# A change to a kernel

A Trainium2 kernel in Tile for eight cores. Each change is traced through the code before it is run; then its result is given, and at the end why.

## The inputs

From the reference program:

~~~python
kernel_name = 'mk_seq_preln_d1_jaxref_r8_90a8a0'
~~~

The reference program's inputs, by name, type and shape, before any split over the cores:

~~~text
L0_attn_hidden_states: bfloat16 [4, 512, 512]
L0_attn_Wq: bfloat16 [4096, 512]
L0_attn_Wk: bfloat16 [1024, 512]
L0_attn_Wv: bfloat16 [1024, 512]
L0_attn_Wo: bfloat16 [512, 4096]
L0_attn_Wg: bfloat16 [4096, 512]
L0_attn_Win: bfloat16 [32, 512]
L0_attn_dt_bias: bfloat16 [32]
L0_attn_A_log_bias: bfloat16 [32]
L0_attn_gnorm_w: bfloat16 [128]
L0_ffn_W: bfloat16 [512, 512]
L0_ffn_b: bfloat16 [512]
L0_ffn_Wq: bfloat16 [256, 512]
L0_ffn_Wk: bfloat16 [256, 512]
L0_ffn_A: bfloat16 [8, 16, 512]
L0_ffn_Bm: bfloat16 [8, 512, 16]
~~~

## The kernel

This version passes the check below.

~~~python
import numpy as np
import concourse.bass as bass
from concourse import mybir
from contextlib import ExitStack
F32 = mybir.dt.float32
BF = mybir.dt.bfloat16
FH = mybir.dt.float16
AF = mybir.ActivationFunctionType
OP = mybir.AluOpType
AX = mybir.AxisListType
GROUPS = [list(range(8))]
RANK = ("core_a", "core_b", "hbm")
NLE = "natural_log_exp_and_others"
def input_shard_spec():
    return {
        "L0_attn_hidden_states": (None, RANK, None),
        "L0_attn_Wq": (RANK, None),
        "L0_attn_Wk": (RANK, None),
        "L0_attn_Wv": (RANK, None),
        "L0_attn_Wg": (RANK, None),
        "L0_attn_Wo": (None, RANK),
        "L0_attn_Win": (RANK, None),
        "L0_attn_dt_bias": (RANK,),
        "L0_attn_A_log_bias": (RANK,),
        "L0_ffn_W": (RANK, None),
        "L0_ffn_Wq": (RANK, None),
        "L0_ffn_Wk": (RANK, None),
        "L0_ffn_A": (RANK, None, None),
        "L0_ffn_Bm": (RANK, None, None),
    }
def _bf16(a):
    import ml_dtypes
    return np.ascontiguousarray(a).astype(ml_dtypes.bfloat16)
def _tables():
    l = np.arange(512, dtype=np.float32)
    inv = (1.0 / 10000.0 ** (np.arange(0, 128, 2, dtype=np.float32) / 128)).astype(np.float32)
    ang = (inv[:, None] * l[None, :]).astype(np.float32)
    cos = np.concatenate([np.cos(ang), np.cos(ang)], 0)
    sin = np.concatenate([-np.sin(ang), np.sin(ang)], 0)
    rope = np.stack([cos, sin], 1).astype(np.float16)
    eye = np.eye(128, dtype=np.float32)
    one = np.ones((128, 128), np.float32)
    tri = np.triu(one)
    low = np.tril(one, -1)
    f32 = np.stack([eye, tri, low, one, -tri], 1)
    sel = np.tile(np.tile(np.eye(16, dtype=np.float32), (8, 1))[:, None, None, :], (1, 4, 4, 1))
    sel *= np.eye(4, dtype=np.float32)[None, :, :, None]
    bft = _bf16(np.concatenate([eye, one / 128, sel.reshape(128, 256)], 1))
    k = np.arange(64)
    j = np.arange(128)
    dl = np.ones((80, 256), np.float16)
    dl[:64, :128] = np.minimum(j, 64)[None, :] == k[:, None] + 1
    dl[:64, 128:] = j[None, :] - 64 == k[:, None]
    dr = np.zeros((80, 4, 128), np.float16)
    dr[:64, :, :64] = np.where(k[:, None] + 1 > k[None, :], -60000.0, 0.0)[:, None, :]
    dr[:64, :, 64:] = np.where(k[:, None] > k[None, :], -60000.0, 0.0)[:, None, :]
    for s in range(2):
        for h in range(4):
            dr[72 + s * 4 + h, h] = 1.0
    dtab = np.concatenate([dl, dr.reshape(80, 512)], 1)
    return rope, f32, bft, eye.astype(np.float16), dtab
def kernel(tc, ins, outs):
    nc = tc.nc
    ins = {k: v[tuple(slice(None) for _ in v.shape)] for k, v in ins.items()}
    E_ = mybir.EngineType
    with tc.manual_schedule(engines={E_.PE, E_.Activation, E_.DVE, E_.SP, E_.Pool}):
        _body(tc, nc, ins, outs[0])
def _body(tc, nc, ins, out):
    x = ins["L0_attn_hidden_states"]
    rope_np, f32_np, bft_np, eyeh_np, dt_np = _tables()
    rope_d = nc.inline_tensor(rope_np, name="ropetab")
    f_d = nc.inline_tensor(f32_np, name="f32tab")
    b_d = nc.inline_tensor(bft_np, name="bftab")
    h_d = nc.inline_tensor(eyeh_np, name="eyeh")
    d_d = nc.inline_tensor(dt_np, name="decaytab")
    def act(o, i, f, **kw):
        return nc.scalar.activation(out=o, in_=i, func=f, **kw)
    tt = nc.vector.tensor_tensor
    mm = nc.tensor.matmul
    NG = dict(skip_group_check=True)
    with ExitStack() as es:
        const = es.enter_context(tc.sbuf_pool(name="const", bufs=1))
        big = es.enter_context(tc.sbuf_pool(name="big", bufs=1))
        work = es.enter_context(tc.sbuf_pool(name="work", bufs=2))
        dram = es.enter_context(tc.tile_pool(name="dram", bufs=1, space=bass.MemoryType.DRAM))
        ps = es.enter_context(tc.psum_pool(name="ps", bufs=1))
        BANKS = {"A": 3, "py": 2, "pm": 3}
        def psum(tag, shape, dt=F32, name="pt"):
            return ps.tile(shape, dt, name=name, tag=tag, bufs=BANKS[tag])
        esA = ExitStack()
        pa = esA.enter_context(tc.sbuf_pool(name="phaseA", bufs=1))
        nc.scalar.preload_act_table_set(NLE)
        xo = [big.tile([128, 512], BF, name=f"xo{p}") for p in range(2)]
        for p in range(2):
            nc.sync.dma_start(out=xo[p][:], in_=x[2 * p : 2 * p + 2].rearrange("b q c -> (b q) c"))
        eyeh = const.tile([128, 128], FH, name="eyeh")
        nc.scalar.dma_start(out=eyeh[:], in_=h_d[:])
        ct = const.tile([128, 512], BF, name="ct")
        nc.sync.dma_start(out=ct[:], in_=b_d[:])
        ident = ct[:, 0:128]
        ones_m = ct[:, 128:256]
        sel = ct[:, 256:512].rearrange("p (t q) -> p t q", t=4)
        wraw = big.tile([128, 16, 512], BF, name="wraw", tag="E")
        wq, wg, wkv = wraw[:, 0:4, :], wraw[:, 4:8, :], wraw[:, 12:14, :]
        win = pa.tile([4, 512], BF, name="win")
        nc.sync.dma_start(out=wkv[:, 0, :], in_=ins["L0_attn_Wk"])
        nc.sync.dma_start(out=wkv[:, 1, :], in_=ins["L0_attn_Wv"])
        nc.sync.dma_start(out=win[:], in_=ins["L0_attn_Win"])
        nc.sync.dma_start(out=wq, in_=ins["L0_attn_Wq"].rearrange("(t p) c -> p t c", p=128))
        cs = const.tile([128, 2, 512], FH, name="cs")
        nc.sync.dma_start(out=cs[:], in_=rope_d[:])
        sm = const.tile([128, 8], BF, name="sm")
        nc.gpsimd.dma_start(out=sm[:, 0:4], in_=ins["L0_attn_dt_bias"].unsqueeze(0).to_broadcast([128, 4]))
        nc.gpsimd.dma_start(out=sm[:, 4:8], in_=ins["L0_attn_A_log_bias"].unsqueeze(0).to_broadcast([128, 4]))
        gnb = const.tile([128, 1], BF, name="gnb")
        nc.gpsimd.dma_start(out=gnb[:], in_=ins["L0_attn_gnorm_w"].unsqueeze(1))
        ft = const.tile([128, 5, 128], F32, name="ft")
        LW = pa.tile([80, 16, 256], FH, name="LW")
        BD = pa.tile([80, 16, 512], FH, name="BD")
        fa = pa.tile([16, 512], BF, name="fa")
        fb = pa.tile([128, 4, 16], BF, name="fb")
        biasr = const.tile([1, 512], BF, name="biasr")
        def late_loads():
            q = nc.gpsimd
            wraw2 = pa.tile([128, 8, 512], BF, name="wraw2", tag="xv")
            wo, fl = wraw2[:, 0:4, :], wraw2[:, 4, :]
            q.dma_start(out=wo, in_=ins["L0_attn_Wo"].rearrange("(t p) c -> p t c", p=128))
            q.dma_start(out=fl[0:64], in_=ins["L0_ffn_W"])
            q.dma_start(out=fl[64:96], in_=ins["L0_ffn_Wq"])
            q.dma_start(out=fl[96:128], in_=ins["L0_ffn_Wk"])
            q.dma_start(out=fa[:], in_=ins["L0_ffn_A"].rearrange("e r c -> (e r) c"))
            q.dma_start(out=fb[:], in_=ins["L0_ffn_Bm"].rearrange("e (t p) r -> p (e t) r", p=128))
            q.dma_start(out=biasr[:], in_=ins["L0_ffn_b"].unsqueeze(0))
            return wo, fl
        eps = const.tile([128, 1], F32, name="eps")
        nc.vector.memset(eps[:], 1e-5)
        one1 = const.tile([128, 1], F32, name="one1")
        nc.vector.memset(one1[:], 1.0)
        def ln_stats(src, n=128):
            st = work.tile([n, 6], F32, name="st")
            mv = work.tile([n, 2], F32, name="mv")
            nc.vector.bn_stats(out=st[:], in_=src)
            nc.vector.bn_aggr(out=mv[:], in_=st[:])
            lv = work.tile([n, 1], F32, name="lv")
            act(lv[:], mv[:, 1:2], AF.Ln, bias=eps[0:n, 0:1])
            rs = work.tile([n, 1], F32, name="rs")
            act(rs[:], lv[:], AF.Exp, scale=-0.5)
            return mv, rs
        def ln_apply(src, dst, mv, rs):
            nc.vector.tensor_scalar(
                out=dst, in0=src, scalar1=mv[:, 0:1], scalar2=rs[:, 0:1], op0=OP.subtract, op1=OP.mult
            )
        xb = [big.tile([128, 8, 256], FH, name=f"xb{b}") for b in range(4)]
        lns = [ln_stats(xo[p][:]) for p in range(2)]
        snds = []
        def send_prep(p):
            xn = work.tile([128, 512], FH, name="xn")
            ln_apply(xo[p][:], xn[:], *lns[p])
            pt = psum("A", [128, 4, 128], FH, name="pxt")
            for kt in range(4):
                nc.tensor.transpose(out=pt[:, kt, :], in_=xn[:, kt * 128 : kt * 128 + 128], identity=eyeh[:])
            for b2 in range(2):
                snd = work.tile([128, 4, 64], FH, name="snd", bufs=4)
                nc.vector.tensor_copy(out=snd[:], in_=pt[:, :, 64 * b2 : 64 * b2 + 64])
                snds.append(snd)
        def bcasts(items):
            with tc.collective(
                replica_groups=GROUPS, shared_outs=[d for d, _, _ in items], sems=len(items)
            ) as cc:
                incs = [
                    cc.remote_dma_broadcast_einops(d, s_, remote_sem=sem, repeat=pat)
                    for (d, s_, pat), sem in zip(items, cc.sems)
                ]
                for (d, _, _), sem, inc in zip(items, cc.sems, incs):
                    cc.wait_inc(sem, inc, acquire=[d])
        send_prep(0)
        send_prep(1)
        bcasts([(xb[b][:], snds[b][:].rearrange("p k q -> p (k q)"), "R p f -> S p R f") for b in range(4)])
        nc.gpsimd.dma_start(out=ft[:], in_=f_d[:])
        nc.gpsimd.dma_start(out=LW[:], in_=d_d[:, 0:256].unsqueeze(1).to_broadcast([80, 16, 256]))
        nc.gpsimd.dma_start(out=BD[:], in_=d_d[:, 256:768].unsqueeze(1).to_broadcast([80, 16, 512]))
        nc.gpsimd.dma_start(out=wg, in_=ins["L0_attn_Wg"].rearrange("(t p) c -> p t c", p=128))
        def xT(b, kt):
            return xb[b][:, :, kt * 64 : kt * 64 + 64]
        wqT = big.tile([128, 4, 512], BF, name="wqT")
        wgT = big.tile([128, 4, 512], BF, name="wgT")
        wkT = big.tile([128, 4, 128], BF, name="wkT")
        wvT = big.tile([128, 4, 132], BF, name="wvT")
        woT = big.tile([128, 4, 512], BF, name="woT")
        gnw = const.tile([128, 1], F32, name="gnw")
        one_r = const.tile([1, 128], BF, name="one_r")
        nc.vector.memset(one_r[:], 1.0)
        mhalf = const.tile([128, 4], F32, name="mhalf")
        nc.vector.memset(mhalf[:], -0.5)
        def tr4(srcs, n=128, rows=128):
            p = psum("A", [n, 4, rows], BF, name="pw")
            for j, s in enumerate(srcs):
                nc.tensor.transpose(out=p[:, j, :], in_=s, identity=ct[0:rows, 0:rows])
            return p
        def kts(s):
            return [s[:, kt * 128 : kt * 128 + 128] for kt in range(4)]
        nc.vector.tensor_copy(out=wkT[:], in_=tr4(kts(wkv[:, 0, :]))[:])
        nc.vector.tensor_copy(out=wvT[:, :, 0:128], in_=tr4(kts(wkv[:, 1, :]))[:])
        nc.vector.tensor_copy(out=wvT[:, :, 128:132], in_=tr4(kts(win[:]), rows=4)[:])
        def wq_tr(kt):
            p = tr4([wq[:, t, kt * 128 : kt * 128 + 128] for t in range(4)])
            d = wqT[:, kt, :].rearrange("p (a b) -> p a b", a=4)
            if kt % 2:
                nc.vector.tensor_copy(out=d, in_=p[:])
            else:
                nc.scalar.copy(out=d, in_=p[:])
        nc.vector.tensor_copy(out=gnw[:], in_=gnb[:])
        def wg_tr(kt):
            p = tr4([wg[:, t, kt * 128 : kt * 128 + 128] for t in range(4)])
            nc.scalar.copy(out=wgT[:, kt, :].rearrange("p (a b) -> p a b", a=4), in_=p[:])
        def wo_tr(h):
            p = tr4([wo[:, t, h * 128 : h * 128 + 128] for t in range(4)])
            act(woT[:, h, :].rearrange("p (a b) -> p a b", a=4), p[:], AF.Copy, scale=gnw[:, 0:1])
        fs = pa.tile([128, 4, 144], BF, name="fs")
        fbs = pa.tile([16, 512], BF, name="fbs")
        fwT = big.tile([128, 8, 576], BF, name="fwT")
        bmT = big.tile([128, 512], BF, name="bmT")
        def ffn_tr():
            nc.scalar.copy(out=fs[:, :, 0:128], in_=tr4(kts(fl))[:])
            nc.scalar.copy(out=fs[:, :, 128:144], in_=tr4(kts(fa[:]), rows=16)[:])
            nc.scalar.copy(
                out=fbs[:], in_=tr4([fb[:, t, :] for t in range(4)], n=16)[:].rearrange("p a b -> p (a b)")
            )
        qT = big.tile([128, 4, 4, 512], FH, name="qT")
        kT = big.tile([128, 4, 512], FH, name="kT")
        vsb = big.tile([128, 16, 128], BF, name="vsb")
        ktok = big.tile([128, 16, 128], FH, name="ktok")
        dz = const.tile([128, 16, 4], F32, name="dz")
        def mm4(p, lts, b):
            for kt in range(4):
                mm(p, lhsT=lts(kt), rhs=xT(b, kt), start=kt == 0, stop=kt == 3)
        def swap(raw, n):
            swp = pa.tile([128, 4, 512], FH, name="swp", bufs=2)
            nc.sync.dma_start(out=swp[0:64, 0:n], in_=raw[64:128, 0:n])
            nc.sync.dma_start(out=swp[64:128, 0:n], in_=raw[0:64, 0:n])
            return swp
        def rope(dst, raw, swp, n):
            tt(out=dst, in0=raw[:, 0:n], in1=cs[:, 0:1, :].to_broadcast([128, n, 512]), op=OP.mult)
            yield
            tt(out=swp[:, 0:n], in0=swp[:, 0:n], in1=cs[:, 1:2, :].to_broadcast([128, n, 512]), op=OP.mult)
            tt(out=dst, in0=dst, in1=swp[:, 0:n], op=OP.add)
            yield
        def k_proj(b, raw):
            p = psum("A", [128, 512], name="pk")
            mm4(p[:], lambda kt: wkT[:, kt, :], b)
            nc.scalar.copy(out=raw[:, b % 2, :], in_=p[:])
        def v_proj(b, xvf):
            for t2 in range(2):
                p = psum("A", [128, 2, 132], name="pv")
                for u in range(2):
                    t = 2 * t2 + u
                    for kt in range(4):
                        mm(
                            p[:, u, :], lhsT=xvf[:, kt, 128 * t : 128 * t + 128], rhs=wvT[:, kt, :],
                            start=kt == 0, stop=kt == 3,
                        )
                c = 4 * b + 2 * t2
                nc.vector.tensor_copy(out=dz[:, c : c + 2, :], in_=p[:, :, 128:132])
                nc.scalar.copy(out=vsb[:, c : c + 2, :], in_=p[:, :, 0:128])
        def k_tok(b):
            p = psum("A", [128, 4, 128], FH, name="pkt")
            for t in range(4):
                nc.tensor.transpose(out=p[:, t, :], in_=kT[:, b, t * 128 : t * 128 + 128], identity=eyeh[:])
            nc.vector.tensor_copy(out=ktok[:, 4 * b : 4 * b + 4, :], in_=p[:])
        ea = const.tile([128, 4], F32, name="ea")
        act(ea[:], sm[:, 4:8], AF.Exp)
        kropes = []
        for pr in range(2):
            raw = pa.tile([128, 4, 512], FH, name="raw", bufs=2)
            xvw = pa.tile([128, 2, 4, 512], FH, name="xv")
            for b in (2 * pr, 2 * pr + 1):
                nc.vector.tensor_copy(
                    out=xvw[:, b % 2].rearrange("p k (r q) -> p k r q", q=64),
                    in_=xb[b][:].rearrange("p r (k q) -> p k r q", q=64),
                )
                k_proj(b, raw)
                v_proj(b, xvw[:, b % 2])
                wq_tr(b)
            swp = swap(raw, 2)
            r = rope(kT[:, 2 * pr : 2 * pr + 2, :], raw, swp, 2)
            next(r)
            kropes.append(r)
        raws = {}
        def q_proj(b, hs):
            if b not in raws:
                raws[b] = pa.tile([128, 4, 512], FH, name="raw", bufs=2)
            for h in hs:
                p = psum("A", [128, 512], name="pq")
                mm4(p[:], lambda kt: wqT[:, kt, h * 128 : h * 128 + 128], b)
                nc.scalar.copy(out=raws[b][:, h, :], in_=p[:])
        gsd = dram.tile([2, 16, 4, 3, 128], FH, name="gsd")
        egd = dram.tile([16, 4, 128], FH, name="egd")
        eG = big.tile([128, 16, 512], FH, name="eG", tag="eG")
        wdec = const.tile([128, 16, 4], F32, name="wdec")
        dec = const.tile([128, 16, 4], F32, name="dec")
        def c64(name):
            return pa.tile([128, 16, 4], F32, name=name)
        def decays():
            z = c64("z")
            tt(out=z[:], in0=dz[:], in1=sm[:, 0:4].unsqueeze(1).to_broadcast([128, 16, 4]), op=OP.add)
            az = c64("az")
            nc.vector.scalar_tensor_tensor(out=az[:], in0=z[:], scalar=-1.0, in1=z[:], op0=OP.mult, op1=OP.min)
            ez = c64("ez")
            act(ez[:], az[:], AF.Exp)
            lz = c64("lz")
            act(lz[:], ez[:], AF.Ln, bias=one1[:, 0:1])
            yield
            dt = c64("dt")
            nc.vector.scalar_tensor_tensor(out=dt[:], in0=z[:], scalar=0.0, in1=lz[:], op0=OP.max, op1=OP.add)
            dtc = c64("dtc")
            nc.vector.tensor_scalar_max(out=dtc[:], in0=dt[:], scalar1=1e-19)
            l3 = pa.tile([128, 2, 64], F32, name="l3")
            act(l3[:], dtc[:].rearrange("p a b -> p (a b)").unsqueeze(1).to_broadcast([128, 2, 64]), AF.Ln)
            g = c64("g")
            nc.vector.scalar_tensor_tensor(
                out=g[:], in0=dt[:], scalar=-1.0, in1=ea[:].unsqueeze(1).to_broadcast([128, 16, 4]),
                op0=OP.mult, op1=OP.mult,
            )
            g3 = pa.tile([128, 2, 64], F32, name="g3")
            nc.vector.tensor_scalar_max(
                out=g3[:], in0=g[:].rearrange("p a b -> p (a b)").unsqueeze(1).to_broadcast([128, 2, 64]), scalar1=-200.0
            )
            yield
            g3f = g3[:].rearrange("p a b -> p (a b)")
            l3f = l3[:].rearrange("p a b -> p (a b)")
            pg = psum("pm", [128, 4, 128], name="pgt")
            pt = pg[:, 3, :].rearrange("p (w a b) -> p w a b", w=2, b=4)
            mm(pg[:, 0, :], lhsT=g3f, rhs=ft[:, 1, :], start=True, stop=True, **NG)
            mm(pg[:, 1, :], lhsT=g3f, rhs=ft[:, 4, :], start=False, stop=False, **NG)
            mm(pg[:, 1, :], lhsT=l3f, rhs=ft[:, 0, :], start=False, stop=True, **NG)
            mm(pg[:, 3, 0:64], lhsT=ft[:, 2, :], rhs=g3[:, 0, :], start=False, stop=True, **NG)
            mm(pg[:, 3, 64:128], lhsT=ft[:, 3, :], rhs=g3[:, 0, :], start=False, stop=True, **NG)
            gs = pa.tile([128, 3, 128], FH, name="gs")
            nc.vector.tensor_copy(out=gs[:, 0:2], in_=pg[:, 0:2, :])
            tt(out=gs[64:128, 0:2], in0=pg[64:128, 0:2, :], in1=gs[64:128, 0:2], op=OP.subtract)
            wd = c64("wd")
            tt(out=wd[:], in0=l3[:, 0, :].rearrange("p (a b) -> p a b", b=4), in1=pt[:, 0], op=OP.add)
            nc.vector.tensor_copy(out=gs[:, 2], in_=gs[:, 1])
            eg = pa.tile([64, 128], FH, name="eg")
            act(eg[:], pg[0:64, 0, :], AF.Exp)
            act(dec[:], pt[:, 1], AF.Exp)
            act(wdec[:], wd[:], AF.Exp)
            nc.sync.dma_start(
                out=gsd[:].rearrange("s c h w i -> (s c h) (w i)"), in_=gs[:].rearrange("p w i -> p (w i)")
            )
            nc.sync.dma_start(out=egd[:].rearrange("c h i -> (c h) i"), in_=eg[:])
            yield
        def decay_loads():
            for s in range(2):
                r = 72 + s * 4
                nc.sync.dma_start(
                    out=LW[r : r + 4], in_=gsd[s, :, :, 1:3, :].rearrange("c h w i -> h c (w i)")
                )
            for h in range(4):
                nc.sync.dma_start(
                    out=BD[64 + 2 * h : 66 + 2 * h, :, h * 128 : h * 128 + 128], in_=gsd[:, :, h, 0, :]
                )
        def load_eG(pr):
            nc.sync.dma_start(
                out=eG[:, 8 * pr : 8 * pr + 8, :].rearrange("p c f -> p (c f)"),
                in_=egd[8 * pr : 8 * pr + 8].rearrange("c h i -> (c h i)").unsqueeze(0).to_broadcast([128, 4096]),
            )
        S = big.tile([128, 4, 3, 512], BF, name="S")
        xss = {}
        def xs_scale(b):
            for n in range(3):
                c = 4 * b + n
                xs = pa.tile([128, 4, 128], BF, name="xs", bufs=4)
                for h in range(4):
                    eng = nc.vector if h < 2 else nc.gpsimd
                    eng.tensor_scalar_mul(out=xs[:, h, :], in0=vsb[:, c, :], scalar1=wdec[:, c, h : h + 1])
                xss[c] = xs
        def states(b, n):
            c = 4 * b + n
            pc = psum("pm", [128, 4, 128], name="pc")
            mm(pc[:], lhsT=ktok[:, c, :], rhs=xss.pop(c)[:], start=True, stop=True)
            if n == 0:
                nc.scalar.copy(out=S[:, b, 0, :], in_=pc[:].rearrange("p a b -> p (a b)"))
            else:
                for h in range(4):
                    hs = slice(h * 128, h * 128 + 128)
                    nc.vector.scalar_tensor_tensor(
                        out=S[:, b, n, hs], in0=S[:, b, n - 1, hs], scalar=dec[:, c, h : h + 1],
                        in1=pc[:, h, :], op0=OP.mult, op1=OP.add,
                    )
        wo, fl = late_loads()
        chain = decays()
        next(chain)
        q_proj(0, range(0, 2))
        next(chain)
        next(kropes[0])
        next(kropes[1])
        q_proj(0, range(2, 4))
        next(chain)
        swp0 = swap(raws[0], 4)
        k_tok(0)
        k_tok(1)
        q_proj(1, range(0, 2))
        xs_scale(0)
        decay_loads()
        r0 = rope(qT[:, 0], raws[0], swp0, 4)
        next(r0)
        k_tok(2)
        k_tok(3)
        q_proj(1, range(2, 4))
        swp1 = swap(raws[1], 4)
        load_eG(0)
        next(r0)
        E = big.tile([128, 16, 4, 128], BF, name="E", tag="E")
        def decay(c):
            pd = psum("py", [128, 4, 128], name="pd")
            for a in range(2):
                sl = slice(64 * a, 64 * a + 64)
                mm(
                    pd[:, :, sl], lhsT=LW[:, c, 128 * a : 128 * a + 128],
                    rhs=BD[:, c, :].rearrange("p (h i) -> p h i", h=4)[:, :, sl], start=True, stop=True, **NG,
                )
            act(E[:, c], pd[:], AF.Exp)
        for n in range(4):
            q_proj(2, [n])
            if n < 2:
                wg_tr(2 * n)
                wg_tr(2 * n + 1)
            if n < 3:
                states(0, n)
            if n >= 2:
                for m in range(3):
                    decay(3 * (n - 2) + m)
        swp2 = swap(raws[2], 4)
        load_eG(1)
        r1 = rope(qT[:, 1], raws[1], swp1, 4)
        next(r1)
        next(r1)
        xs_scale(1)
        r2 = rope(qT[:, 2], raws[2], swp2, 4)
        next(r2)
        for n in range(4):
            q_proj(3, [n])
            for m in range(3):
                if 6 + 3 * n + m < 16:
                    decay(6 + 3 * n + m)
            if n == 1:
                next(r2)
            if n >= 1:
                states(1, n - 1)
        swp3 = swap(raws[3], 4)
        xs_scale(2)
        r3 = rope(qT[:, 3], raws[3], swp3, 4)
        gate = big.tile([128, 4, 4, 512], BF, name="gate")
        def scores(c):
            b, tk = c // 4, slice(c % 4 * 128, c % 4 * 128 + 128)
            psc = psum("pm", [128, 4, 128], name="psc")
            mm(psc[:], lhsT=kT[:, b, tk], rhs=qT[:, b, :, tk], start=True, stop=True)
            tt(out=E[:, c], in0=psc[:], in1=E[:, c], op=OP.mult)
            if c % 4:
                e = eG[:, c, :].rearrange("p (h i) -> p h i", h=4)
                nc.gpsimd.tensor_tensor(out=e, in0=qT[:, b, :, tk], in1=e, op=OP.mult)
        def gate_unit(u):
            b, h = u // 4, u % 4
            p = psum("A", [128, 512], name="pg")
            mm4(p[:], lambda kt: wgT[:, kt, h * 128 : h * 128 + 128], b)
            act(gate[:, b, h, :], p[:], AF.Silu)
            scores(u)
        def chunk_a(c):
            b, n = c // 4, c % 4
            py = psum("py", [128, 4, 128], name="py")
            mm(py[:], lhsT=vsb[:, c, :], rhs=E[:, c], start=True, stop=True, **NG)
            if n > 0:
                for h in range(4):
                    hs = slice(h * 128, h * 128 + 128)
                    mm(py[:, h, :], lhsT=S[:, b, n - 1, hs], rhs=eG[:, c, hs], start=False, stop=True, **NG)
            act(E[:, c], py[:], AF.Square)
            g = gate[:, b, :, n * 128 : n * 128 + 128]
            tt(out=g, in0=py[:], in1=g, op=OP.mult)
        rss, y2s, parts = {}, {}, {}
        def rstd(c):
            ms = psum("pm", [128, 4], name="ms")
            for h in range(4):
                mm(ms[:, h : h + 1], lhsT=E[:, c, h, :], rhs=ones_m[:, 0:1], start=True, stop=True, **NG)
            me = work.tile([128, 4], F32, name="me")
            nc.vector.tensor_scalar_add(out=me[:], in0=ms[:], scalar1=1e-5)
            rss[c] = work.tile([128, 4], BF, name="rss", bufs=5)
            nc.gpsimd.tensor_tensor(out=rss[c][:], in0=me[:], in1=mhalf[:], op=OP.pow)
        def chunk_c(c):
            b, n = c // 4, c % 4
            if n == 0:
                y2s[b] = pb.tile([128, 4, 4, 128], BF, name="y2")
            pr_ = psum("pm", [128, 4, 128], name="prr")
            for h in range(4):
                mm(
                    pr_[:, h, :], lhsT=rss[c][:, h : h + 1].to_broadcast([128, 128]), rhs=ident,
                    start=True, stop=True, **NG,
                )
            g = gate[:, b, :, n * 128 : n * 128 + 128]
            y2 = y2s[b]
            for a in range(2):
                w16 = slice(16 * (2 * n + a), 16 * (2 * n + a) + 16)
                tt(
                    out=y2[:, :, :, w16],
                    in0=g[:, :, 64 * a : 64 * a + 64].rearrange("p h (t u) -> p h t u", u=16),
                    in1=pr_[:, :, 64 * a : 64 * a + 64].rearrange("p h (t u) -> p h t u", u=16),
                    op=OP.mult,
                )
        def wo_piece(b, t, done):
            nt = 2 if b == 3 else 4
            if t % nt == 0:
                parts[b] = pb.tile([128, nt, 512], BF, name="part", tag=f"part{nt}")
            po = psum("A", [128, 512], name="po")
            for h in range(4):
                mm(po[:], lhsT=y2s[b][:, h, t, :], rhs=woT[:, h, :], start=h == 0, stop=h == 3)
            nc.scalar.copy(out=parts[b][:, t % nt, :], in_=po[:])
            if t % nt == nt - 1:
                done(b, parts[b], t + 1 - nt)
        red = big.tile([128, 512], BF, name="red")
        def reduce_rows(b, part, t0):
            dst = red[64 * b : 64 * b + 64, :]
            ctx = ExitStack()
            cc = ctx.enter_context(
                tc.collective(replica_groups=GROUPS, shared_outs=[dst], shared_ins=[part[:]], sems=1)
            )
            (s,) = cc.sems
            inc = cc.remote_dma_broadcast_einops(
                dst, part[:], remote_sem=s, reduce="R (S p) t c -> S (t p) c", op=OP.add
            )
            def finish():
                cc.wait_inc(s, inc, acquire=[dst], acquire_for_writing=[part[:]])
                ctx.close()
            pending.append(finish)
        pending = []
        def ffn(n, p2, groups, dst):
            px = psum(p2, [n, 512], name="px")
            pkh = psum(p2, [n, 8, 48], name="pkh")
            for g, addends in enumerate(groups):
                for i, (lt, rh) in enumerate(addends):
                    mm(px[:], lhsT=lt, rhs=rh, start=i + g == 0, stop=False, **NG)
                if g + 1 < len(groups):
                    yield
            mv, rs = ln_stats(px[:], n)
            xn = pb.tile([n, 512], FH, name="xnf")
            ln_apply(px[:], xn[:], mv, rs)
            yield
            pft = psum("A", [128, 4, n], FH, name="pft")
            for kt in range(4):
                nc.tensor.transpose(out=pft[:, kt, :], in_=xn[:, kt * 128 : kt * 128 + 128], identity=eyeh[0:n, 0:n])
            xT_ = pb.tile([128, 4, n], FH, name="xTf")
            nc.vector.tensor_copy(out=xT_[:], in_=pft[:])
            yield
            pq = psum("A", [n, 8, 32], name="pqf")
            for d, o, w in ((pkh, 96, 48), (pq, 64, 32)):
                for kt in range(4):
                    a = kt * 144 + o
                    mm(d[:], lhsT=xT_[:, kt, :], rhs=fwT[:, :, a : a + w], start=kt == 0, stop=kt == 3)
            ksb = pb.tile([n, 8, 48], F32, name="ksb")
            nc.scalar.copy(out=ksb[:], in_=pkh[:])
            pr_ = pb.tile([n, 8, 32], F32, name="prod")
            nc.vector.scalar_tensor_tensor(
                out=pr_[:], in0=pq[:], scalar=float(1.0 / np.sqrt(32.0)), in1=ksb[:, :, 0:32], op0=OP.mult, op1=OP.mult
            )
            sc = work.tile([n, 8], F32, name="scf")
            nc.vector.tensor_reduce(out=sc[:], in_=pr_[:], axis=AX.X, op=OP.add)
            mx = work.tile([n, 1], F32, name="mx")
            nc.vector.tensor_reduce(out=mx[:], in_=sc[:], axis=AX.X, op=OP.max, negate=True)
            ex = work.tile([n, 8], F32, name="ex")
            sm_ = work.tile([n, 1], F32, name="smx")
            act(ex[:], sc[:], AF.Exp, bias=mx[:, 0:1], accum_out=sm_[:])
            yield
            mm(px[:], lhsT=one_r[0:1, 0:n], rhs=biasr[:], start=False, stop=False, **NG)
            for kt in range(4):
                o = kt * 144
                mm(px[:], lhsT=xT_[:, kt, :], rhs=fwT[:, :, o : o + 64], start=False, stop=False, **NG)
            yield
            rv = work.tile([n, 1], F32, name="rv")
            nc.vector.reciprocal(out=rv[:], in_=sm_[:])
            hw = pb.tile([n, 8, 16], BF, name="hw")
            nc.vector.scalar_tensor_tensor(
                out=hw[:], in0=ksb[:, :, 32:48], scalar=rv[:, 0:1], in1=ex[:].unsqueeze(2).to_broadcast([n, 8, 16]),
                op0=OP.mult, op1=OP.mult,
            )
            pht = psum("A", [128, n], BF, name="pht")
            nc.tensor.transpose(out=pht[:], in_=hw[:].rearrange("p a b -> p (a b)"), identity=ct[0:n, 0:n])
            hT = pb.tile([128, n], BF, name="hT")
            nc.vector.tensor_copy(out=hT[:], in_=pht[:])
            yield
            mm(px[:], lhsT=hT[:], rhs=bmT[:], start=False, stop=True, **NG)
            yo = pb.tile([n, 512], BF, name="yo")
            nc.scalar.copy(out=yo[:], in_=px[:])
            yos[dst] = yo
            yield
        yos = {}
        def residual(b):
            r = slice(64 * (b % 2), 64 * (b % 2) + 64)
            return ident[r, r], xo[b // 2][r, :]
        def run(g, k):
            for _ in range(k):
                next(g)
        def a2a(b, part, t0):
            cc, sem = tail
            d = rx[b][:, t0 : t0 + part.shape[1], :]
            i = b - 2 + t0 // 2
            incs[i] = cc.remote_dma_broadcast_einops(
                d.rearrange("p t c -> p (t c)"), part[:].rearrange("p t c -> p (t c)"), remote_sem=sem[i],
                rearrange="R (S p) f -> S (R p) f",
            )
        def arrive(b, t0, nt):
            cc, sem = tail
            i = b - 2 + t0 // 2
            cc.wait_inc(sem[i], incs[i], acquire=[rx[b][:, t0 : t0 + nt, :]])
        def gather(b, i):
            cc, sem = tail
            al = alls[:, 0] if b == 0 else alls[64 * (b - 2) : 64 * (b - 2) + 64, 1]
            inc = cc.remote_dma_broadcast_einops(al, yos[b][:], remote_sem=sem[i], repeat="R q c -> S q R c")
            cc.wait_inc(sem[i], inc, acquire=[al])
            for b2 in range(2 if b == 0 else 1):
                nc.sync.dma_start(
                    out=out[b + b2].rearrange("(r q) c -> q r c", q=64), in_=al[64 * b2 : 64 * b2 + 64],
                )
        rx, incs = {}, {}
        esT = ExitStack()
        for u in range(27):
            if u < 16:
                gate_unit(u)
            if 4 <= u < 20:
                chunk_a(u - 4)
            if u == 0 or u == 2:
                next(r3)
            if u == 1:
                ffn_tr()
            if 2 <= u < 5:
                states(2, u - 2)
            elif 6 <= u < 9:
                states(3, u - 6)
            if u == 5:
                xs_scale(3)
            if 3 <= u < 7:
                wo_tr(u - 3)
            if u == 7:
                bcasts(
                    [
                        (fwT[:], fs[:].rearrange("p a b -> p (a b)"), "R p f -> S p R f"),
                        (bmT[:], fbs[:], "R p f -> S (R p) f"),
                    ]
                )
            if u == 8:
                esA.close()
                pb = es.enter_context(tc.sbuf_pool(name="phaseB", bufs=2, reuse_waits="tile"))
            if u == 18:
                nc.scalar.preload_act_table_set(NLE)
            if u == 21:
                alls = big.tile([128, 2, 8, 512], BF, name="alls", tag="eG")
                for b in (2, 3):
                    rx[b] = pb.tile([128, 4, 512], BF, name=f"rx{b}", bufs=1)
            if u in (18, 22):
                pending.pop()()
            if u == 22:
                cc = esT.enter_context(
                    tc.collective(
                        replica_groups=GROUPS, shared_outs=[rx[2][:], rx[3][:], alls[:]], sems=6,
                    )
                )
                tail = cc, cc.sems
            if 5 <= u < 21:
                rstd(u - 5)
            if u in (8, 9):
                chunk_c(u - 8)
            if 9 <= u < 23:
                chunk_c(u - 7)
            if u == 24:
                f0 = ffn(128, "py", [[(ident, red[:]), (ident, xo[0][:])]], 0)
            if u in (24, 26):
                run(f0, 1)
            if 11 <= u:
                wo_piece((u - 11) // 4, (u - 11) % 4, reduce_rows if u < 19 else a2a)
        def arrived(b):
            return [(sel[:, t, :], rx[b][:, t, :]) for t in range(4)]
        f2 = ffn(64, "pm", [[residual(2)] + arrived(2)], 2)
        a3 = arrived(3)
        f3 = ffn(64, "py", [[residual(3)] + a3[:2], a3[2:]], 3)
        run(f0, 1)
        arrive(2, 0, 4)
        run(f2, 1)
        arrive(3, 0, 2)
        run(f3, 1)
        run(f0, 2)
        arrive(3, 2, 2)
        run(f3, 1)
        run(f2, 2)
        run(f3, 1)
        run(f0, 1)
        gather(0, 3)
        run(f3, 1)
        run(f2, 2)
        run(f3, 1)
        run(f2, 1)
        gather(2, 4)
        run(f3, 2)
        gather(3, 5)
        esT.close()
~~~

## The check

Each version is built for the chip and then run in the instruction-level simulator with its race detector on. The run must end, and the outputs must be finite and agree with the reference within bounds. A version can fail by a data race, a semaphore race, a deadlock, NaN or inf, wrong values, a read of memory that it has not written, or a refusal by the build. The simulator fills memory that was never written with NaN and refuses most reads of bytes that still belong to an earlier tile. Tile gives a tile its slot at its first write; tiles of one tag take their slots in the order in which the code first writes them, while other ready work may be reordered; a deadlock over slots is found when the kernel is built.

## Change 1, to the kernel above

~~~diff
--- before.py
+++ after.py
@@ -43,9 +43,8 @@
     tri = np.triu(one)
     low = np.tril(one, -1)
     f32 = np.stack([eye, tri, low, one, -tri], 1)
-    sel = np.tile(np.tile(np.eye(16, dtype=np.float32), (8, 1))[:, None, None, :], (1, 4, 4, 1))
-    sel *= np.eye(4, dtype=np.float32)[None, :, :, None]
-    bft = _bf16(np.concatenate([eye, one / 128, sel.reshape(128, 256)], 1))
+    sel = np.tile(np.eye(16, 240, 112, dtype=np.float32), (8, 1))
+    bft = _bf16(np.concatenate([eye, one / 128, sel], 1))
     k = np.arange(64)
     j = np.arange(128)
     dl = np.ones((80, 256), np.float16)
@@ -95,11 +94,10 @@
             nc.sync.dma_start(out=xo[p][:], in_=x[2 * p : 2 * p + 2].rearrange("b q c -> (b q) c"))
         eyeh = const.tile([128, 128], FH, name="eyeh")
         nc.scalar.dma_start(out=eyeh[:], in_=h_d[:])
-        ct = const.tile([128, 512], BF, name="ct")
+        ct = const.tile([128, 496], BF, name="ct")
         nc.sync.dma_start(out=ct[:], in_=b_d[:])
         ident = ct[:, 0:128]
         ones_m = ct[:, 128:256]
-        sel = ct[:, 256:512].rearrange("p (t q) -> p t q", t=4)
         wraw = big.tile([128, 16, 512], BF, name="wraw", tag="E")
         wq, wg, wkv = wraw[:, 0:4, :], wraw[:, 4:8, :], wraw[:, 12:14, :]
         win = pa.tile([4, 512], BF, name="win")
@@ -119,7 +117,7 @@
         BD = pa.tile([80, 16, 512], FH, name="BD")
         fa = pa.tile([16, 512], BF, name="fa")
         fb = pa.tile([128, 4, 16], BF, name="fb")
-        biasr = const.tile([1, 512], BF, name="biasr")
+        bias = const.tile([128, 512], BF, name="bias")
         def late_loads():
             q = nc.gpsimd
             wraw2 = pa.tile([128, 8, 512], BF, name="wraw2", tag="xv")
@@ -130,7 +128,7 @@
             q.dma_start(out=fl[96:128], in_=ins["L0_ffn_Wk"])
             q.dma_start(out=fa[:], in_=ins["L0_ffn_A"].rearrange("e r c -> (e r) c"))
             q.dma_start(out=fb[:], in_=ins["L0_ffn_Bm"].rearrange("e (t p) r -> p (e t) r", p=128))
-            q.dma_start(out=biasr[:], in_=ins["L0_ffn_b"].unsqueeze(0))
+            q.dma_start(out=bias[:], in_=ins["L0_ffn_b"].unsqueeze(0).to_broadcast([128, 512]))
             return wo, fl
         eps = const.tile([128, 1], F32, name="eps")
         nc.vector.memset(eps[:], 1e-5)
@@ -188,8 +186,6 @@
         wvT = big.tile([128, 4, 132], BF, name="wvT")
         woT = big.tile([128, 4, 512], BF, name="woT")
         gnw = const.tile([128, 1], F32, name="gnw")
-        one_r = const.tile([1, 128], BF, name="one_r")
-        nc.vector.memset(one_r[:], 1.0)
         mhalf = const.tile([128, 4], F32, name="mhalf")
         nc.vector.memset(mhalf[:], -0.5)
         def tr4(srcs, n=128, rows=128):
@@ -407,13 +403,16 @@
         next(r0)
         k_tok(2)
         k_tok(3)
-        q_proj(1, range(2, 4))
+        for n in (2, 3):
+            q_proj(1, [n])
+            wg_tr(2 * n - 4)
+            wg_tr(2 * n - 3)
         swp1 = swap(raws[1], 4)
         load_eG(0)
         next(r0)
         E = big.tile([128, 16, 4, 128], BF, name="E", tag="E")
         def decay(c):
-            pd = psum("py", [128, 4, 128], name="pd")
+            pd = psum("A", [128, 4, 128], name="pd")
             for a in range(2):
                 sl = slice(64 * a, 64 * a + 64)
                 mm(
@@ -423,14 +422,10 @@
             act(E[:, c], pd[:], AF.Exp)
         for n in range(4):
             q_proj(2, [n])
-            if n < 2:
-                wg_tr(2 * n)
-                wg_tr(2 * n + 1)
             if n < 3:
                 states(0, n)
-            if n >= 2:
-                for m in range(3):
-                    decay(3 * (n - 2) + m)
+            decay(2 * n)
+            decay(2 * n + 1)
         swp2 = swap(raws[2], 4)
         load_eG(1)
         r1 = rope(qT[:, 1], raws[1], swp1, 4)
@@ -441,9 +436,8 @@
         next(r2)
         for n in range(4):
             q_proj(3, [n])
-            for m in range(3):
-                if 6 + 3 * n + m < 16:
-                    decay(6 + 3 * n + m)
+            decay(8 + 2 * n)
+            decay(9 + 2 * n)
             if n == 1:
                 next(r2)
             if n >= 1:
@@ -532,7 +526,8 @@
                 ctx.close()
             pending.append(finish)
         pending = []
-        def ffn(n, p2, groups, dst):
+        def ffn(p2, groups, dst, early):
+            n = 128
             px = psum(p2, [n, 512], name="px")
             pkh = psum(p2, [n, 8, 48], name="pkh")
             for g, addends in enumerate(groups):
@@ -569,32 +564,34 @@
             sm_ = work.tile([n, 1], F32, name="smx")
             act(ex[:], sc[:], AF.Exp, bias=mx[:, 0:1], accum_out=sm_[:])
             yield
-            mm(px[:], lhsT=one_r[0:1, 0:n], rhs=biasr[:], start=False, stop=False, **NG)
+            hT = pb.tile([128, n], BF, name="hT")
+            def head():
+                rv = work.tile([n, 1], F32, name="rv")
+                nc.vector.reciprocal(out=rv[:], in_=sm_[:])
+                hw = pb.tile([n, 8, 16], BF, name="hw")
+                nc.vector.scalar_tensor_tensor(
+                    out=hw[:], in0=ksb[:, :, 32:48], scalar=rv[:, 0:1], in1=ex[:].unsqueeze(2).to_broadcast([n, 8, 16]),
+                    op0=OP.mult, op1=OP.mult,
+                )
+                pht = psum("A", [128, n], BF, name="pht")
+                nc.tensor.transpose(out=pht[:], in_=hw[:].rearrange("p a b -> p (a b)"), identity=ct[0:n, 0:n])
+                nc.vector.tensor_copy(out=hT[:], in_=pht[:])
+            if early:
+                head()
+                yield
             for kt in range(4):
                 o = kt * 144
                 mm(px[:], lhsT=xT_[:, kt, :], rhs=fwT[:, :, o : o + 64], start=False, stop=False, **NG)
-            yield
-            rv = work.tile([n, 1], F32, name="rv")
-            nc.vector.reciprocal(out=rv[:], in_=sm_[:])
-            hw = pb.tile([n, 8, 16], BF, name="hw")
-            nc.vector.scalar_tensor_tensor(
-                out=hw[:], in0=ksb[:, :, 32:48], scalar=rv[:, 0:1], in1=ex[:].unsqueeze(2).to_broadcast([n, 8, 16]),
-                op0=OP.mult, op1=OP.mult,
-            )
-            pht = psum("A", [128, n], BF, name="pht")
-            nc.tensor.transpose(out=pht[:], in_=hw[:].rearrange("p a b -> p (a b)"), identity=ct[0:n, 0:n])
-            hT = pb.tile([128, n], BF, name="hT")
-            nc.vector.tensor_copy(out=hT[:], in_=pht[:])
-            yield
+            if not early:
+                yield
+                head()
             mm(px[:], lhsT=hT[:], rhs=bmT[:], start=False, stop=True, **NG)
-            yo = pb.tile([n, 512], BF, name="yo")
-            nc.scalar.copy(out=yo[:], in_=px[:])
+            yield
+            yo = pb.tile([128, 512], BF, name="yo")
+            tt(out=yo[:], in0=px[:], in1=bias[:], op=OP.add)
             yos[dst] = yo
             yield
         yos = {}
-        def residual(b):
-            r = slice(64 * (b % 2), 64 * (b % 2) + 64)
-            return ident[r, r], xo[b // 2][r, :]
         def run(g, k):
             for _ in range(k):
                 next(g)
@@ -610,15 +607,18 @@
             cc, sem = tail
             i = b - 2 + t0 // 2
             cc.wait_inc(sem[i], incs[i], acquire=[rx[b][:, t0 : t0 + nt, :]])
-        def gather(b, i):
+        def gather(pr, i):
             cc, sem = tail
-            al = alls[:, 0] if b == 0 else alls[64 * (b - 2) : 64 * (b - 2) + 64, 1]
-            inc = cc.remote_dma_broadcast_einops(al, yos[b][:], remote_sem=sem[i], repeat="R q c -> S q R c")
-            cc.wait_inc(sem[i], inc, acquire=[al])
-            for b2 in range(2 if b == 0 else 1):
-                nc.sync.dma_start(
-                    out=out[b + b2].rearrange("(r q) c -> q r c", q=64), in_=al[64 * b2 : 64 * b2 + 64],
-                )
+            for b2 in range(2):
+                b = 2 * pr + b2
+                incs["g", b] = cc.remote_dma_broadcast_einops(
+                    alls[:, b, :], yos[pr][64 * b2 : 64 * b2 + 64], remote_sem=sem[i + b2], repeat="R (a j) c -> S (R a) (j c)",
+                    sizes={"j": 4},
+                )
+            for b2 in range(2):
+                b = 2 * pr + b2
+                cc.wait_inc(sem[i + b2], incs["g", b], acquire=[alls[:, b, :]])
+                nc.sync.dma_start(out=out[b].rearrange("(p j) c -> p (j c)", j=4), in_=alls[:, b, :])
         rx, incs = {}, {}
         esT = ExitStack()
         for u in range(27):
@@ -651,7 +651,7 @@
             if u == 18:
                 nc.scalar.preload_act_table_set(NLE)
             if u == 21:
-                alls = big.tile([128, 2, 8, 512], BF, name="alls", tag="eG")
+                alls = big.tile([128, 4, 2048], BF, name="alls", tag="eG")
                 for b in (2, 3):
                     rx[b] = pb.tile([128, 4, 512], BF, name=f"rx{b}", bufs=1)
             if u in (18, 22):
@@ -659,7 +659,7 @@
             if u == 22:
                 cc = esT.enter_context(
                     tc.collective(
-                        replica_groups=GROUPS, shared_outs=[rx[2][:], rx[3][:], alls[:]], sems=6,
+                        replica_groups=GROUPS, shared_outs=[rx[2][:], rx[3][:], alls[:]], sems=7,
                     )
                 )
                 tail = cc, cc.sems
@@ -670,33 +670,29 @@
             if 9 <= u < 23:
                 chunk_c(u - 7)
             if u == 24:
-                f0 = ffn(128, "py", [[(ident, red[:]), (ident, xo[0][:])]], 0)
+                f0 = ffn("py", [[(ident, red[:]), (ident, xo[0][:])]], 0, True)
             if u in (24, 26):
                 run(f0, 1)
             if 11 <= u:
                 wo_piece((u - 11) // 4, (u - 11) % 4, reduce_rows if u < 19 else a2a)
-        def arrived(b):
-            return [(sel[:, t, :], rx[b][:, t, :]) for t in range(4)]
-        f2 = ffn(64, "pm", [[residual(2)] + arrived(2)], 2)
-        a3 = arrived(3)
-        f3 = ffn(64, "py", [[residual(3)] + a3[:2], a3[2:]], 3)
+        def arrived(b, ts):
+            os_ = [64 * (b - 2) + 16 * t for t in ts]
+            return [(ct[:, 368 - o : 496 - o], rx[b][:, t, :]) for o, t in zip(os_, ts)]
+        f1 = ffn(
+            "pm", [[(ident, xo[1][:])] + arrived(2, range(4)), arrived(3, (0, 1)), arrived(3, (2, 3))], 1, False
+        )
         run(f0, 1)
         arrive(2, 0, 4)
-        run(f2, 1)
+        run(f1, 1)
         arrive(3, 0, 2)
-        run(f3, 1)
-        run(f0, 2)
+        run(f1, 1)
+        run(f0, 1)
         arrive(3, 2, 2)
-        run(f3, 1)
-        run(f2, 2)
-        run(f3, 1)
+        run(f1, 1)
+        run(f0, 1)
+        run(f1, 1)
         run(f0, 1)
         gather(0, 3)
-        run(f3, 1)
-        run(f2, 2)
-        run(f3, 1)
-        run(f2, 1)
-        gather(2, 4)
-        run(f3, 2)
-        gather(3, 5)
+        run(f1, 4)
+        gather(1, 5)
         esT.close()
~~~

### Trace

1. The diff in order.
- `_tables`: the selector becomes a [128, 240] band, and `bft` becomes [128, 496].
- `ct` is [128, 496] and the `sel` view goes. `biasr` [1, 512] becomes `bias` [128, 512], loaded by a broadcast DMA. `one_r` goes.
- `wg_tr` moves into the `q_proj(1, …)` loop. `pd` moves from tag "py" to "A". Decays run two per trip.
- `ffn` always has n = 128, gains `early`, has no bias matmul, and adds bias on the vector engine.
- `gather` sends per batch with a new pattern and two semaphores. `alls` is [128, 4, 2048], and `sems=7`.
- The tail runs two generators, `f0` and `f1`.

2. Does the band select the right rows? `np.eye(16, 240, 112)` puts a one at column p + 112, and it is tiled over 8 blocks. In `ct` the one stands at 256 + 112 + p%16 = 368 + p%16. `ct[:, 368 - o : 496 - o]` then has its one at j = o + p%16.
- b=2, t=0: o=0, columns 368..495, j = 0..15.
- b=2, t=3: o=48, j = 48..63.
- b=3, t=3: o=112, columns 256..383, j = 112..127.

No slice goes below 256 or above 496. Row 64(b-2)+16t+p matches `xo[1]`, whose rows are "(b q)" of batches 2 and 3. The other rows get zero times finite data.

3. Is every byte of `rx` present before it is read? `f1` has three groups. Group 0 reads `rx[2]`, after `arrive(2, 0, 4)`. Group 1 reads t = 0, 1 of `rx[3]`, after `arrive(3, 0, 2)`. Group 2 follows `arrive(3, 2, 2)`. `arrived` only forms access patterns, and `rx` exists since u = 21. Closed.

4. Do the generators reach their sends? `f0` with one group yields after the layer norm (1), `xT_` (2), `ex` (3), head (4), the last matmul (5) and `yo` (6). It is run at u=24 (1), u=26 (2), then four times: 3, 4, 5, 6. `yos[0]` is set before `gather(0, 3)`. `f1` yields at group 0, group 1, layer norm, `xT_`, `ex`, the W matmuls, the last matmul, `yo`: eight. It is run 1+1+1+1+4 = 8. `yos[1]` is set before `gather(1, 5)`. No StopIteration arises.

5. `px` accumulation: the only `start` is i + g == 0, a write of 128 partitions by 512 columns, so the bits are cleared and set for the whole bank. Later matmuls use `start=False` and add, as the Trainium skill's PSUM page states for set bits. The layer norm reads the partial sum, and a later matmul writes the same tile; Tile orders those accesses. Removing the ones-row matmul removes only the bias, which `tt(out=yo[:], in0=px[:], in1=bias[:], op=OP.add)` restores. That instruction has one PSUM input and one SBUF input, and writes SBUF: legal. `bias` is filled on all 128 partitions by the DMA in `late_loads`.

6. PSUM slots. `f0` holds `px` and `pkh` in the two "py" banks; the last `py` belongs to `chunk_a(15)` at u = 19, read in the same trip. `f1` takes two of three "pm" banks; `prr` ends at u = 22. "A" serves `pft`, `pqf`, `pht`, each consumed in the step that writes it. The tail order in "A" is `f0` `pqf`, `f0` `pht`, `f1` `pft`, `f1` `pqf`, `f1` `pht`, so no cycle appears.

7. `pd` in "A": each trip writes `pq`, read by the scalar copy, then two `pd`, each read by the scalar Exp. Scalar order follows matmul order, so a slot frees before its third successor needs it. Both halves of `pd` use `start=True` on disjoint columns and nothing accumulates afterwards. Indices: 0..7 in the first loop, 8..15 in the second; all sixteen exactly once.

8. Could E overwrite `wraw` before Wg is read? Both share tag "E". `wg_tr` now gets 2n-4, 2n-3 for n = 2, 3: kt 0, 1, 2, 3, all before `E` is first written by `decay(0)`. The key and value weights and `wq_tr` are read earlier still. The release of `wraw` therefore depends only on earlier instructions. `decay_loads` is also issued earlier, so `LW` and `BD` have their rows through Tile's dependencies.

9. Work and phaseB slots: `ex`, `smx`, `ksb`, `hT`, `yo`, `xTf` each have two buffers and two users, so nothing of `f0` is overwritten by `f1`. `head` closes over the generator's own tiles. Space: `bias` takes the bytes per partition that `biasr` already reserved; `ct` shrinks and `one_r` goes.

10. Semaphores. The exchange uses b - 2 + t0//2: 0 for b=2, then 1 and 2 for b=3. `gather(0, 3)` uses 3 and 4, `gather(1, 5)` 5 and 6. Seven in all, each with one sender pattern and one wait. Keys ("g", b) do not meet the integer keys.

11. Is the gather layout right? Row q = 4a + j of core R goes to partition 16R + a, free offset 512j. The store reads `"(p j) c -> p (j c)"`: output row 4(16R + a) + j = 64R + q. Right. `alls` holds 4·2048 = 8192 elements, as before and as `eG` does; `eG` readers end at u = 19, before the collective opens at u = 22.

12. Can the send address it? The source splits partitions as (a j), while the destination has j in the free dimension. The DMA page of the Trainium skill warns that a non-leading dim stepping whole partitions mis-addresses. Whether the helper emits a, j as one such pattern or separates j is not printed. The existing `reduce="R (S p) t c -> S (t p) c"` asks for the mirror case, a free dimension turned into partitions at the destination, so the helper is meant to lower partition regrouping; the source direction remains the open point. `sizes` supplies the otherwise undetermined j.

13. Forecast: counts, bands, slots and semaphores all close. The riskiest new access is the `yos` source regrouped by `(a j)`; its index map closes against the store's `(p j)`, and only the helper's lowering stays unseen. If it failed, a build refusal would be the likeliest form. A pass is expected.

Verdict before the run: it passes the check (chance of passing: 75 in 100).

### Result

The version passed the check.

## Why change 1 passed

A near version deadlocked:

~~~text
concourse.bass_interp.DeadlockException: Deadlock detected!
Tile E_551 (needed by I-577, InstActivation from kernel.py::76) is waiting for a slot of tag 'E' (without tag= or offset=, a tile's tag is its name) of pool 'big' (bufs=1); all of that tag's slots are held by wraw_122.
Tile pw_588 (needed by I-589, InstMatmult from kernel.py::194) is waiting for a slot of tag 'A' of pool 'ps' (bufs=3); all of that tag's slots are held by pd_574, pd_578, pq_582.
If the tiles on a line above must be live at the same time, raise bufs= for their tag or give some of them another tag.
[cut]
~~~

From that version to this one:

~~~diff
--- before.py
+++ after.py
@@ -404,5 +404,8 @@
         k_tok(2)
         k_tok(3)
-        q_proj(1, range(2, 4))
+        for n in (2, 3):
+            q_proj(1, [n])
+            wg_tr(2 * n - 4)
+            wg_tr(2 * n - 3)
         swp1 = swap(raws[1], 4)
         load_eG(0)
@@ -420,7 +423,4 @@
         for n in range(4):
             q_proj(2, [n])
-            if n < 2:
-                wg_tr(2 * n)
-                wg_tr(2 * n + 1)
             if n < 3:
                 states(0, n)
~~~

The place most easily broken is the hand-over of tag "E" in pool "big" (bufs=1) from `wraw` to `E`, now that `pd` lives in tag "A". `wg` is a view of `wraw`, so `E` gets its slot only after the last `wg_tr` has read it. In the near version `wg_tr(2 * n)` still stood in the `q_proj(2, [n])` loop, after which `decay(0)` and `decay(1)` already ran in trip 0. The message shows the cycle: `act(E[:, c], pd[:], AF.Exp)` waits for the slot held by wraw_122, while pw_588 waits for a slot of "A", held by pd_574, pd_578 and pq_582. The `pd` tiles free only after their Exp, and the scalar copy that frees pq_582, the `pq` of trip 1, comes after those Exps on the same engine. In code order pw_588 is the `pw` of `wg_tr(2)` in trip 1, a reader of `wraw` that has yet to run, so `wraw` cannot be released.

The passing version places all four calls, `wg_tr(2 * n - 4)` and `wg_tr(2 * n - 3)` for n = 2, 3, in the `q_proj(1, [n])` loop, so every reader of `wraw` precedes the first write of `E`. The kernel before the change was safe with trips 0 and 1 for `wg_tr` and `if n >= 2` for the decays. The deciding rules are that a tile takes its slot at its first write, which comes from the stated check, and that under `tc.manual_schedule` each engine keeps code order, so the scalar copy cannot pass the waiting Exps; the message shows the tiles that wait and the tiles that hold the slots.

On a chip. No chip run of this version is shown, and a pass in the simulator leaves that open.

The trace in hindsight. Step 8 decided it: it lists kt 0, 1, 2, 3 of `wg_tr` "all before `E` is first written by `decay(0)`", which is exactly what the near version lacks. Step 7 is incomplete there: its claim that an "A" slot frees in time holds only if the Exp can run, which needs step 8.

The tail order in "A" that step 6 gives agrees with the run calls; `f0` `pft` comes before it, at u = 26.

Step 12 rested on the unprinted helper; the pass settles that doubt for build and simulator.

To carry over. When a PSUM tile moves to another tag, or its consumer moves earlier, check that the consumer's output slot does not wait for readers that still need that same PSUM tag.
